# A change to a kernel

A Trainium2 kernel in raw Bass. Each change is traced through the code before it is run; then its result is given, and at the end why.

## The inputs

The reference program's inputs, by name, type and shape:

~~~text
x: float32 [16, 256, 128]
ctx_1024: float32 [16, 64, 128]
fside_BxSxS2_0: float32 [16, 256, 64]
mask_BxS2_ik0: int32 [16, 64]
mask_1x1xSxS2_ik0: int32 [1, 1, 256, 64]
mask_SxS2_bk1: bool [256, 64]
mask_BxS2_bf0: bool [16, 64]
g_xattn: float32 [4]
g_ffn: float32 [4]
L0_xattn_Wq_w: float32 [128, 128]
L0_xattn_Wq_b: float32 [128]
L0_xattn_Wk_w: float32 [128, 128]
L0_xattn_Wk_b: float32 [128]
L0_xattn_Wv_w: float32 [128, 128]
L0_xattn_Wv_b: float32 [128]
L0_xattn_Wo_w: float32 [128, 128]
L0_xattn_Wo_b: float32 [128]
L0_ffn_gate_w: float32 [8, 128]
L0_ffn_W1: float32 [8, 128, 512]
L0_ffn_b1: float32 [8, 512]
L0_ffn_W2: float32 [8, 512, 128]
L0_ffn_b2: float32 [8, 128]
L0_ffn_sW1: float32 [128, 512]
L0_ffn_sb1: float32 [512]
L0_ffn_sW2: float32 [512, 128]
L0_ffn_sb2: float32 [128]
L1_xattn_w_q: float32 [128, 128]
L1_xattn_b_q: float32 [128]
L1_xattn_w_k: float32 [128, 128]
L1_xattn_b_k: float32 [128]
L1_xattn_w_v: float32 [128, 128]
L1_xattn_b_v: float32 [128]
L1_xattn_w_o: float32 [128, 128]
L1_xattn_b_o: float32 [128]
L1_ffn_weight: float32 [128, 128]
L2_xattn_Wq: float32 [128, 128]
L2_xattn_bq: float32 [128]
L2_xattn_Wk: float32 [128, 128]
L2_xattn_bk: float32 [128]
L2_xattn_Wv: float32 [128, 128]
L2_xattn_bv: float32 [128]
L2_xattn_Wo: float32 [128, 128]
L2_xattn_bo: float32 [128]
L2_ffn_w_gate: float32 [128, 16]
L2_ffn_w_noise: float32 [128, 16]
L2_ffn_W1: float32 [16, 128, 256]
L2_ffn_b1: float32 [16, 256]
L2_ffn_W2: float32 [16, 256, 128]
L2_ffn_b2: float32 [16, 128]
L3_xattn_Wq: float32 [128, 128]
L3_xattn_bq: float32 [128]
L3_xattn_Wk: float32 [128, 128]
L3_xattn_bk: float32 [128]
L3_xattn_Wv: float32 [128, 128]
L3_xattn_bv: float32 [128]
L3_xattn_Wo: float32 [128, 128]
L3_xattn_bo: float32 [128]
L3_ffn_switch_w: float32 [128, 8]
L3_ffn_switch_b: float32 [8]
L3_ffn_w1: float32 [8, 128, 512]
L3_ffn_b1: float32 [8, 512]
L3_ffn_w2: float32 [8, 512, 128]
L3_ffn_b2: float32 [8, 128]
~~~

## The kernel

This version passes the check below. Parts that the changes do not touch are left out, as marked.

~~~python
from contextlib import ExitStack
import numpy as np
import concourse.bass as bass
from concourse import mybir
ALU = mybir.AluOpType
ACT = mybir.ActivationFunctionType
AXX = mybir.AxisListType.X
AXXY = mybir.AxisListType.XY
F32 = mybir.dt.float32
I32 = mybir.dt.int32
U32 = mybir.dt.uint32
U8 = mybir.dt.uint8
P = 128
B, S, SK, D = 16, 256, 64, 128
NH, DK = 16, 8
NT = B * S // P
# ... lines 17 to 19 left out
QT = S // P
GH = 4
NG = NH // GH
NP = NH // 2
LAYERS = 4
E0, F0 = 8, 512
CHOICES = (2, 1)
# ... lines 27 to 41 left out
NB = (LAYERS - 1) * B
NU = NB * QT
NV = 2 * DK + 2
VW = B * NP * NV
NS = 6
RT3 = 5 * HT * E0 + 2 * (HT // 2 + HT) * E0
AHEAD = 2
FIRST, FINAL = -4, NB + 6
# ... lines 50 to 54 left out
class Stage:
    def __init__(self, std=None, xn=None, xt=None, xnT=None, xs=None, kept=None, xa=None, ctx=None, kraw=None, vraw=None, kv=None, qp=None, qT=None, kblk=None, vblk=None, scores=None, mx=None, sub=None,
                 t=None, pT=None, o=None, attnT=None, y=None, x=None, esc=None, esum=None, erec=None, prob=None,
# ... lines 58 to 60 left out
        self.scores, self.mx, self.sub, self.t, self.pT, self.o = scores, mx, sub, t, pT, o
# ... lines 62 to 68 left out
ATT_STEPS = dict(kraw=B, vraw=B, kv=B, qp=B, qT=B, kblk=B, vblk=B, scores=B, mx=NT, sub=NT, esc=NT, esum=NT, erec=NT, prob=NT,
                 t=2 * NT, pT=2 * NT, o=NT, attnT=NT, y=NT, x=NT)
FFN_NAMES = "up act y x dup dact dy copied xgt xgT ye ix"
def build(nc, ins, out, sorted_x, sorted_y, sorted_z, token_y):
    ctx = ExitStack()
    with ctx:
# ... lines 75 to 82 left out
        ctxz = sb("ctxz", [P, (2 * B + 1) * SK])
        ident = sb("ident", [P, P])
        hmask = sb("hmask", [P, GH, SK])
# ... lines 86 to 90 left out
        bkm = sb("bkm", [P, LAYERS - 1, GH])
# ... lines 92 to 98 left out
        bias1 = sb("bias1", [P, B, QT, SK])
        bias2 = sb("bias2", [P, QT, SK])
        bias3 = sb("bias3", [P, B, QT, SK])
        mk1 = bias3[:, 0:B // 2].rearrange("p b t k -> p (b t k)").bitcast(I32).rearrange("p (b k) -> p b k", b=B)
        mk2 = sb("mk2", [P, QT, SK], I32)
        mk3 = sb("mk3", [P, QT, SK], U8)
        kp3 = sb("kp3", [P, B, SK], U8)
        pen3 = sb("pen3", [P, QT, SK])
# ... lines 107 to 127 left out
        kblk = sb("kblk", [P, 2, GH, SK])
# ... lines 129 to 131 left out
        pT = sb("pT", [P, 2, NP, P])
# ... lines 133 to 146 left out
        hs = pT[:, 0].rearrange("p a q -> p (a q)").rearrange("p (s f n) -> p s f n", s=2, f=F0 // P)
        yb = pT[:, 1].rearrange("p a q -> p (a q)").rearrange("p (s n) -> p s n", s=2)
        pen1, pkp = (xrows[:, k * NT // 4:(k + 1) * NT // 4, :].rearrange("p t d -> p (t d)").rearrange("p (b k) -> p b k", b=B) for k in range(2))
# ... lines 150 to 152 left out
        pTf = pT[:].rearrange("p s a q -> p (s a q)")
# ... lines 154 to 181 left out
        yslots = [late[:, k * CT:(k + 1) * CT] for k in range(3)] + [pT[:, 1].rearrange("p a q -> p (a q)")[:, k * CT:(k + 1) * CT] for k in range(2)]
# ... lines 183 to 198 left out
        psM = pb("psM")
        psO = pb("psO", (P, 2, 512))
        psV, psB, psY = psO[:, 0, :], psO[:, 1, :], psM[:]
# ... lines 202 to 209 left out
        FF = [Stage(**stages(f"ffn{n}", dict.fromkeys(names.split(), 0), 1)[0])
# ... lines 211 to 219 left out
        s_t, s_pT, s_pv = sem("probs_turned"), sem("probs_turned_kept"), sem("values_weighted")
        s_oT, s_oN, s_rc, s_on = sem("sums_kept"), sem("outputs_turned"), sem("sums_inverted"), sem("outputs_scaled")
        s_ont, s_onT, s_y, s_res = sem("heads_turned"), sem("heads_kept"), sem("projected"), sem("attention_added")
        s_qp, s_qT, s_s, s_kv = sem("queries"), sem("queries_kept"), sem("scores"), sem("keys_values_kept")
# ... lines 224 to 228 left out
        s_bx, s_b2 = sem("attention_bias_added"), sem("expert_bias_added")
        s_full, s_free = sem("shared_bank_filled"), sem("shared_bank_read")
# ... lines 231 to 248 left out
        def tile_of(b, qt):
            return b * QT + qt
# ... lines 251 to 309 left out
        def _(sp_):
# ... lines 311 to 336 left out
                sp_.dma_start(w1[:, e], ins["w10"][e]).then_inc(ld["ffn0"], 16)
                sp_.dma_start(w2[:, e], ins["w20"][e].rearrange("(c p) h -> p c h", p=P)).then_inc(ld["ffn0"], 16)
            sp_.dma_start(mk1, ins["mk1"].partition_broadcast(P)).then_inc(ld["mask"], 16)
            sp_.dma_start(mk2[:], ins["mk2"].rearrange("(t p) k -> p t k", p=P)).then_inc(ld["mask"], 16)
            sp_.dma_start(mk3[:], ins["mk3"].rearrange("(t p) k -> p t k", p=P)).then_inc(ld["mask"], 16)
            sp_.dma_start(kp3[:], ins["kp3"].partition_broadcast(P)).then_inc(ld["mask"], 16)
            sp_.dma_start(bias1[:], ins["bias1"].rearrange("b (t p) k -> p b t k", p=P)).then_inc(ld["mask"], 16)
            sp_.dma_start(token[:], ins["token"]).then_inc(ld["blank"], 16)
            for h in range(2):
                sp_.dma_start(sorted_z[h], ins["blank"]).then_inc(ld["blank"], 16)
            sp_.dma_start(wq4[:], ins["wq4"]).then_inc(ld["ffn1"], 16)
            for e in range(E2):
                sp_.dma_start(w21[:, e], ins["w12"][e]).then_inc(ld["ffn2"], 16)
                sp_.dma_start(w22[:, e], ins["w22"][e].rearrange("(c p) h -> p c h", p=P)).then_inc(ld["ffn2"], 16)
            sp_.dma_start(b21[:], ins["b21"]).then_inc(ld["ffn2"], 16)
            sp_.dma_start(b22[:], ins["b22"].partition_broadcast(P)).then_inc(ld["ffn2"], 16)
            sp_.wait_ge(s_setup, 2)
            with sp_.Fori(0, ROWS // CT) as g:
                sp_.dma_start(sorted_x[bass.ds(g * CT, CT), :].rearrange("(t p) d -> p t d", p=P), zeros.rearrange("p (t d) -> p t d", t=CH)).then_inc(ld["zero"], 16)
# ... lines 356 to 362 stand in the diff
                sp_.dma_start(b2[:, 0:E0], ins["b23"].partition_broadcast(P)).then_inc(ld["ffn3"], 16)
                last_moe_sync(sp_)
            for c0, c1 in ((0, NC // 2), (NC // 2, NC // 2 + 2), (NC // 2 + 2, NC - 1), (NC - 1, NC)):
                sp_.wait_ge(*FF[3].x(c1))
                sp_.dma_start(out[c0 * CT:c1 * CT].rearrange("(t p) d -> p t d", p=P), x[:, c0 * CH:c1 * CH, :]).then_inc(s_out, 16)
            sp_.wait_ge(s_out, 4 * 16)
        def statistics(n, tile, count):
            for t in range(count):
                nc.vector.bn_stats(st[:, bass.ds(tile + t, 1), :], x[:, bass.ds(tile + t, 1), :]).then_inc(s_bn1 if n == 2 else s_stat, 1)
        def ln_vector(dve, n):
            q = LN[n]
            if n == 0:
                for h in range(2):
                    dve.wait_ge(ld[f"x{h}"], 16)
                    statistics(0, h * HT, HT)
            dve.wait_ge(s_stat, (LN_PLACE[n] + 1) * NT)
            even, odd = st[:, :, 0:3], st[:, :, 3:6]
            v, y, a, b_ = (vr[:, k] for k in range(4))
# ... lines 381 to 424 left out
        def units(unit, tail):
            for k in range(NT + tail):
                unit(k, k // QT, k // QT % 2, k % QT, k)
# ... lines 428 to 462 left out
        def known(k, low, high=NT + 2):
            return k is None or low <= k < high
        def att_tensor(pe, l):
# ... lines 466 to 468 left out
            def keys_values(b, s):
                nc.tensor.matmul(psM[:, S:S + SK], wat[:, l, 1, :], ctxz[:, bass.ds(b * 2 * SK + SK, SK)], start=True, stop=True)
                for h in range(2):
                    at = S + SK + h * D // 2
                    mm = nc.tensor.matmul(psM[:, at:at + D // 2], ctxz[:, b * 2 * SK + (1 - h) * SK:b * 2 * SK + (3 - h) * SK],
                                          wat[:, l, 2, h * D // 2:(h + 1) * D // 2], start=True, stop=True)
                mm.then_inc(q.kv.sem, 1)
            def scores(b, s, first):
# ... lines 477 to 480 left out
                for g in range(NG):
                    r = slice(32 * g, 32 * g + 32)
                    for qt in range(QT):
# ... lines 484 to 486 left out
            def transpose_rows(u, j, h, first):
                if not first:
                    pe.wait_ge(*q.pT(2 * u + h))
# ... lines 490 to 493 left out
            def times_values(u, s, qt, h):
                pe.wait_ge(*q.pT(2 * u + h + 1))
                for g in (2 * h, 2 * h + 1):
                    for pp in range(2):
                        a = 2 * g + pp
                        mm = nc.tensor.matmul(psO[32 * g:32 * g + 32, qt, 0:P], vblk[:, s, a, :], pT[:, qt, a, :],
# ... lines 500 to 502 left out
            def unit(u, b, s, qt, k):
                j = 2 * s + qt
                last_s = s if qt else 1 - s
                if turned_at(k - 1) is not None:
# ... lines 507 to 510 left out
                if qt == 0 and known(k, 0, NT - 2 * QT):
# ... lines 512 to 524 left out
                if turned_at(k) is not None:
                    pe.wait_ge(*q.pT(min(2 * u + 2, 2 * NT)))
# ... lines 527 to 530 left out
                if k == NT - 2 * QT:
                    pe.wait_ge(*q.vraw(B))
                    pe.wait_ge(*q.qT(B))
                if k >= NT - 2 * QT:
                    router_logits(pe, k - (NT - 2 * QT))
                if qt == 0 and known(k, 0, NT - 2 * QT):
# ... lines 537 to 558 left out
            for k in range(NT + 2):
                unit(k, k // QT, k // QT % 2, k % QT, k)
        def att_scalar(act, l):
# ... lines 562 to 574 left out
            def evac_rows(u, qt, h):
                act.wait_ge(*q.t(2 * u + h + 1))
                nc.scalar.activation(pT[:, qt, 4 * h:4 * h + 4, :].rearrange("p a q -> p (a q)"), psT[:, :], ACT.Copy).then_inc(q.pT.sem, 1)
# ... lines 578 to 580 left out
            def unit(u, b, s, qt, k):
                evac_rows(u, qt, 0)
                if qt == 0 and known(k, 0, NT - 2 * QT):
# ... lines 584 to 588 left out
                if turned_at(k) is not None:
# ... lines 590 to 625 left out
        def att_vector(dve, l, norm_chunk):
            q = AT[l]
            def score_rows(u, b, j, first, early):
# ... lines 629 to 631 left out
                nc.vector.tensor_reduce(mx[:, j, :], src.rearrange("p g (h k) -> p k g h", h=GH), AXXY, ALU.max).then_inc(q.mx.sem, 1)
# ... lines 633 to 635 left out
                for e in range(2):
                    op = nc.vector.tensor_tensor(sp[:, j, e * S * 2:(e + 1) * S * 2].rearrange("p (k g h) -> p k g h", g=NG // 2, h=GH),
                                                 src[:, 2 * e:2 * e + 2].rearrange("p g (h k) -> p k g h", h=GH),
                                                 mx[:, j, :].rearrange("p (k a c) -> p k a c", a=1, c=1).broadcast_to([P, SK, NG // 2, GH]),
# ... lines 640 to 687 left out
        def att_gpsimd(pool, l):
            q = AT[l]
            def keys(b, s, early):
# ... lines 691 to 693 left out
                nc.gpsimd.tensor_tensor(kblk[:, s, :, :], kraw[:, s, :].rearrange("p (a k) -> p a k", a=1).broadcast_to([P, GH, SK]),
# ... lines 695 to 710 left out
            def unit(u, b, s, qt, k):
                j = 2 * s + qt
                if qt == 0 and known(k, 0, NT - 2 * QT):
                    keys(b + 2, s, False)
                if qt == 1 and known(k, 0, NT - QT):
# ... lines 716 to 720 left out
                if spread_at(k) is not None:
                    spread_chunk(pool, spread_at(k))
            for b in range(2):
                keys(b, b, True)
# ... lines 725 to 874 left out
        def route_parts(dve, h):
# ... lines 876 to 888 left out
            def choose():
                dve.wait_ge(s_free, turn["logits", 2 * NC + (h + 1) * (NC // 2) - 1] + 1)
# ... lines 891 to 896 left out
            def rank():
# ... lines 898 to 900 left out
                dve.wait_ge(s_full, turn["rank", h] + 1)
# ... lines 902 to 905 left out
                nc.vector.tensor_tensor(cnt, ps[:, 0], upto[:, src, hh - 1:hh + HT - 1], ALU.add).then_inc(s_free, 1)
# ... lines 907 to 910 left out
            def place_rows():
# ... lines 912 to 915 left out
                dve.wait_ge(s_free, turn["rank", h] + 1)
# ... lines 917 to 1050 left out
        def moe_scalar(act, r, keep_last=None):
# ... lines 1052 to 1066 left out
            for g in range(GROUPS[r]):
                for t in range(group_size(r, g)):
                    j = first_tile(r, g) + t
                    gelu(j)
                    if r == 0 and KEYS_TILE < j <= KEYS_TILE + GH:
# ... lines 1072 to 1100 left out
        def moe_vector(dve, r, take_last=None, choose_second=None, rank_second=None, place_second=None, second_gates=None):
# ... lines 1102 to 1115 left out
            def output_of_one(g, t):
                n = group_size(1, g)
                dve.wait_ge(*q.y(first_tile(1, g) + t + 1))
                if t == 0:
                    dve.wait_ge(*q.copied(first_tile(1, g) + n))
                    dve.wait_ge(s_ys[g % YS], scattered(g % YS, g))
                nc.vector.tensor_tensor(yslots[g % YS][:, t * P:(t + 1) * P], moe_out[1][:, (first_tile(1, g) + t) % 2, t * P:(t + 1) * P], b2copy[:, g % 2, t, :], ALU.add).then_inc(q.ye.sem, 1)
            def outputs(g):
                s, n = g % 2, group_size(r, g)
                dve.wait_ge(*q.y(first_tile(r, g) + n))
                dve.wait_ge(*q.copied(first_tile(r, g) + n))
                if r:
                    if g >= YS:
                        dve.wait_ge(s_ys[g % YS], scattered(g % YS, g))
                    nc.vector.tensor_tensor(yslots[g % YS][:, 0:n * P], moe_out[r][:, s, 0:n * P], b2copy[:, s, 0:n].rearrange("p t d -> p (t d)"), ALU.add).then_inc(q.ye.sem, 1)
                    return
                if g > 1:
                    dve.wait_ge(s_st[r][s], g // 2 * 16)
                nc.vector.tensor_tensor(yb[:, s, 0:n * P], moe_out[r][:, s, 0:n * P], b2copy[:, s, 0:n].rearrange("p t d -> p (t d)"), ALU.add).then_inc(q.ye.sem, 1)
# ... lines 1135 to 1141 stand in the diff
            ahead = 4 if r else 3
            for j in range(ahead):
                copy_weights(j)
            if r:
                take_last()
                choose_second()
            n = GROUPS[r]
            m = n - (1 if r == 0 else 0) - NC // 2
            for g in range(n):
                if m <= g < m + NC // 2:
                    if r == 0 and g == m:
                        gates_vector(dve)
                    if r:
                        combine_last(dve, 0, g - m)
                    else:
                        combine(dve, 0, 0, g - m)
                if r and g >= SINGLE:
                    for t in range(group_size(r, g)):
                        for j in range(ahead, min(first_tile(r, g) + t + 4, TOTAL[r])):
# ... lines 1161 to 1176 left out
        def penalties(pool):
# ... lines 1178 to 1183 left out
            for qt in range(QT):
                nc.gpsimd.tensor_tensor(bias1[:, :, qt, :], bias1[:, :, qt, :], pen1, ALU.add).then_inc(s_pen, 1)
                nc.gpsimd.tensor_tensor(bias3[:, :, qt, :], pkp, pen3[:, qt, :].rearrange("p (a k) -> p a k", a=1).broadcast_to([P, B, SK]),
                                        ALU.add).then_inc(s_pen, 1)
            pool.wait_ge(s_pen, 8)
        def fetch(pool, r, c, part):
            nch = CHOICES[r]
            nt, s, k = CH * nch, c % 2, c // 2
            if k and part[0] == 0:
                pool.wait_ge(s_ga[r][s], k * nt * 16)
            if r == 0 and c >= NC // 2 and part[0] == 0:
                pool.wait_ge(*FF[0].x(NC + c - NC // 2 + 1))
            at = c * nt % NT
            for m in part:
                nc.gpsimd.indirect_dma_start(fetched[:, at + m, :], None, sorted_y[0:SHARED * CT if c < NC // 2 else TOTAL[0] * P], bass.IndirectOffsetOnAxis(rows[:, c * nt + m:c * nt + m + 1], 0)).then_inc(s_ga[r][s], 16)
# ... lines 1199 to 1203 left out
        def moe_gpsimd(pool, r):
# ... lines 1205 to 1215 left out
            for t in range(NT):
                for m in range(CHOICES[0]):
                    at = t * CHOICES[0] + m
                    nc.gpsimd.indirect_dma_start(sorted_x, bass.IndirectOffsetOnAxis(rows[:, at:at + 1], 0), xrows[:, t, :], None).then_inc(s_sc[0][t // HT], 16)
# ... lines 1220 to 1260 left out
        def setup_tensor(pe):
            pe.wait_ge(s_tw, 1)
            for l in range(1, LAYERS):
                at = psM[:, l * D:(l + 1) * D]
                nc.tensor.matmul(at, bvc[:, l - 1:l].broadcast_to([P, P]), wat[:, l, 3, :], start=True, stop=False)
                nc.tensor.matmul(at, ones1[:, :], bo[:, l, :], start=False, stop=True)
            nc.tensor.matmul(psM[:, 0:1], mmean[:, :], wab[:, 0:1], start=True, stop=True).then_inc(s_ws, 1)
        def setup_vector(dve):
# ... lines 1269 to 1275 left out
            at = 2 * (LAYERS - 1) + 1
            nc.vector.tensor_scalar(gc2[:, :], tg[:, LAYERS + 2:LAYERS + 3].broadcast_to([P, E2]), low * top, None, ALU.mult).then_inc(s_four, 1)
            dve.wait_ge(s_four, at + 1)
            nc.vector.tensor_scalar(gc2[:, 1:2], tg[:, LAYERS + 2:LAYERS + 3], top, None, ALU.mult).then_inc(s_four, 1)
            dve.wait_ge(s_four, at + 2)
# ... lines 1281 to 1283 left out
            for e in range(1, E2):
                dve.wait_ge(s_four, at + 2 + E2 + e)
                nc.vector.scalar_tensor_tensor(b2c[:], b22[:, e, :], gc2[:, e:e + 1], b2c[:], ALU.mult, ALU.add).then_inc(s_four, 1)
        FOUR_SET = 2 * (LAYERS - 1) + 1 + 2 + 1 + E2 + E2 - 1
        def layer(n):
            return 1 + n // B
        def query_norm(n):
            return (n + 4) // 2 if n % 2 == 0 and 0 <= (n + 4) // 2 < NB // 2 else None
        def ffn_norm(n):
            return (n - 4) // 2 if n % 2 == 0 and 0 <= (n - 4) // 2 < 3 * B // 2 else None
        def keys_at(n):
            return {-3: (1, 0), 0: (1, 1), 2: (2, 0), 4: (2, 1), 14: (3, 0), 16: (3, 1)}.get(n)
# ... lines 1296 to 1298 left out
        def combine_at(n):
            return n - 2 if 0 <= n - 2 < NC else None
# ... lines 1301 to 1304 left out
        def ternary_at(n):
            return (n - 7) // 2 if n % 2 and 0 <= (n - 7) // 2 < B // 2 else None
# ... lines 1307 to 1311 left out
        CLOSING, OWN_SHIFT = 2 * NC + NC // 2 - 1, NU - 2
        def quick(c):
            return c is not None and c > 2 * NC + 1
        def behind(c):
            return quick(c) and c != CLOSING
        def logits_at(n):
# ... lines 1318 to 1323 left out
            return c if c < 3 * NC and behind(c) else None
        def normalise_ffn(n):
            return ffn_norm(n) if quick(ffn_norm(n)) else None if quick(ffn_norm(n - 1)) else ffn_norm(n - 1)
        def turn_ffn(n):
            return ffn_norm(n - 1) if quick(ffn_norm(n - 1)) else None if quick(ffn_norm(n - 2)) else ffn_norm(n - 2)
        def scatter_at(n):
            return {NB - 2: range(0, 12), NB: range(12, 16)}.get(n)
        RANK_AT = NB - 4
        RANK_TILE, PLACE_TILE = 4, 7
        KEYS_TILE, FIRST_TILE, ROWS_TILE = 58, 67, 69
        turn = {("keys", 1, 0): 0, ("query", 0): 1}
        normed = {("query", 0): 0}
        for n in range(FIRST, FINAL):
            if logits_at(n) is not None and not quick(logits_at(n)):
                turn["logits", logits_at(n)] = len(turn)
            for kind, c in (("query", query_norm(n - 1)), ("ffn", turn_ffn(n))):
                if c is not None and not (kind == "ffn" and behind(c)) and (kind, c) != ("query", 0):
                    normed[kind, c] = len(normed)
                    turn[kind, c] = len(turn)
            if keys_at(n) and keys_at(n) != (1, 0):
                turn[("keys",) + keys_at(n)] = len(turn)
            if values_at(n):
                turn[("values",) + values_at(n)] = len(turn)
            if quick(logits_at(n)):
                turn["logits", logits_at(n)] = len(turn)
            if behind(turn_ffn(n)):
                normed["ffn", turn_ffn(n)] = len(normed)
                turn["ffn", turn_ffn(n)] = len(turn)
            if ternary_at(n) is not None:
                turn["ternary", ternary_at(n)] = len(turn)
            if down_at(n) is not None:
                turn["down", down_at(n)] = len(turn)
            if combine_at(n) is not None:
                turn["fetched", combine_at(n)] = len(turn)
            if n == RANK_AT:
                turn["rank", 0] = len(turn)
        turn["rank", 1] = len(turn)
        def precomputed(kind, c):
            return kind == "query" and c < NC // 2
        inverse = {}
        for n in range(FIRST, FINAL):
            count = len(set(inverse.values()))
            for kind, c in (("query", query_norm(n)), ("ffn", ffn_norm(n))):
                if c is not None and not precomputed(kind, c):
                    inverse[kind, c] = count
        def inverted(n):
            chunks = sorted(c % NC for c in (query_norm(n), ffn_norm(n)) if c is not None)
            return slice(chunks[0], chunks[-1] + 1, max(chunks[-1] - chunks[0], 1)), len(chunks)
        place = {}
        for n in range(FIRST, FINAL):
            both = [(kind, c) for kind, c in (("query", query_norm(n)), ("ffn", ffn_norm(n))) if c is not None]
            for use in both:
                place[use] = sorted(c % NC for _, c in both).index(use[1] % NC)
        def vals(l, b, p):
            at = (b * NP + p) * NV
            return valsZ[l][:, at:at + 32]
        def keysof(l):
            return keysZ[l].rearrange("p (b j k) -> p b j k", b=B, j=GH)
        def normed_rows(use):
            kind, c = use
            if kind == "ffn" and c >= 2 * NC:
# ... lines 1385 to 1388 left out
        def early_keys_tensor(pe):
            pe.wait_ge(s_four, FOUR_SET)
            nc.tensor.matmul(psY, wat[:, 1, 1, :], ctx3[:, 1:1 + B:2, :], start=True, stop=True).then_inc(s_full, 1)
        def early_keys_scalar(act, j):
            if j == 0:
                act.wait_ge(s_full, turn["keys", 1, 0] + 1)
            op = nc.scalar.activation(keysof(1)[:, 0:8, j, :], psY.rearrange("p (b k) -> p b k", b=8), ACT.Identity, bias=bkm[:, 0, j:j + 1], scale=hmask[:, j, 0:1])
            if j == GH - 1:
                op.then_inc(s_free, 1)
        def early_norm_scalar(act, tiles):
            if tiles[0] == 0:
                act.wait_ge(s_first, 1)
            for t in tiles:
                op = nc.scalar.activation(normed_rows(("query", 0))[:, t, :], x[:, t, :], ACT.Identity, bias=lnb0[:, 0, t:t + 1], scale=lnr0[:, 0, t:t + 1])
            if tiles[-1] == CH - 1:
                op.then_inc(s_xn, 1)
        def early_rows_tensor(pe):
            pe.wait_ge(s_xn, 1)
            pe.wait_ge(s_free, turn["query", 0])
            for t in range(CH):
                mm = nc.tensor.transpose(psY[:, t * P:(t + 1) * P], normed_rows(("query", 0))[:, t, :], ident[:])
            mm.then_inc(s_full, 1)
        def early_rows_scalar(act):
            act.wait_ge(s_full, turn["query", 0] + 1)
            nc.scalar.activation(xq[0], psY, ACT.Copy).then_inc(s_free, 1)
        def stream_tensor(pe):
            def take_bank(use):
                if turn[use]:
                    pe.wait_ge(s_free, turn[use])
            def keys(l, h):
                take_bank(("keys", l, h))
                nc.tensor.matmul(psB, wat[:, l, 1, :], ctx3[:, 1 + h * B:1 + (h + 1) * B:2, :], start=True, stop=True).then_inc(s_full, 1)
            def values(l, g):
# ... lines 1422 to 1424 left out
                mm.then_inc(s_full, 1)
            def norm_rows(use):
                pe.wait_ge(s_xn, normed[use] + 1)
                take_bank(use)
                for t in range(CH):
                    mm = nc.tensor.transpose(psB[:, t * P:(t + 1) * P], normed_rows(use)[:, t, :], ident[:])
                mm.then_inc(s_full, 1)
            def logits(c):
                pe.wait_ge(s_free, turn["ffn", c] + 1)
# ... lines 1434 to 1436 left out
                mm.then_inc(s_full, 1)
            def ranks(h):
# ... lines 1439 to 1442 left out
                nc.tensor.matmul(psB[:, HT * E0:2 * HT * E0], onesm[:, :], oh, start=True, stop=True).then_inc(s_full, 1)
            def queries(n):
                pe.wait_ge(s_free, turn["query", n // 2] + 1)
                if n > AHEAD + 2:
                    pe.wait_ge(s_res, n - AHEAD - 2)
                nc.tensor.matmul(psY[:, 0:S], wat[:, layer(n), 0, :], xq[n // 2 % 2][:, n % 2 * S:n % 2 * S + S], start=True, stop=True).then_inc(s_qp, 1)
            def scores(n):
                pe.wait_ge(s_qT, n + 1)
                pe.wait_ge(s_free, turn["keys", layer(n), n % B // 8] + 1)
                if n:
                    pe.wait_ge(s_add, 2 * n)
                if up_at(n - AHEAD) is not None:
                    pe.wait_ge(s_relu, 4 * (up_at(n - AHEAD) + 1))
                kb = keysof(layer(n))
                for qt in range(QT):
                    for g in range(NG):
                        r = slice(32 * g, 32 * g + 32)
                        mm = nc.tensor.matmul(psS[:, g, qt * 256:qt * 256 + 256], qTs[r, n % 2, qt * P:(qt + 1) * P],
                                              kb[r, n % B].rearrange("p j k -> p (j k)"), start=True, stop=True)
                mm.then_inc(s_s, 1)
            def turn_probs(u, h):
                if h == 0:
                    pe.wait_ge(s_shift, u + 1)
                if u or h:
                    pe.wait_ge(s_pT, 2 * u + h)
                for i in range(4):
# ... lines 1469 to 1487 stand in the diff
                pe.wait_ge(s_oT, n + 1)
                for k in range(4):
                    mm = nc.tensor.transpose(psV[:, k * P:(k + 1) * P], oTs[:, k * P:(k + 1) * P], ident[:])
# ... lines 1491 to 1505 stand in the diff
            def ternary(c):
                pe.wait_ge(s_free, turn["ffn", c] + 1)
                take_bank(("ternary", c))
                for t in range(CH):
                    mm = nc.tensor.matmul(psB[:, t * P:(t + 1) * P], xf[c % 2][:, t * P:(t + 1) * P], wq4[:], start=True, stop=True)
                mm.then_inc(s_full, 1)
            def four_up(i, n):
                c = B // 2 + i // 2
                pe.wait_ge(s_free, turn["ffn", c] + 1)
                pe.wait_ge(s_add, min(2 * (n + AHEAD), NU))
                if i:
                    pe.wait_ge(s_relu, 4 * i)
                for k in range(4):
                    e, f = 2 * (i % 2) + k // 2, k % 2
                    nc.tensor.matmul(psS[:, k, :], w21[:, e, f * P:(f + 1) * P], xf[c % 2], start=True, stop=True).then_inc(s_up, 1)
            def four_down(i):
                pe.wait_ge(s_relu, 4 * i + 4)
                take_bank(("down", i))
                for t in range(CH):
                    for k in range(4):
                        e, f = 2 * (i % 2) + k // 2, k % 2
                        mm = nc.tensor.matmul(psB[:, t * P:(t + 1) * P], fourT[:, i % 2, k, t * P:(t + 1) * P], w22[:, e, f, :], start=(k == 0), stop=(k == 3))
                mm.then_inc(s_full, 1)
            for n in range(FIRST, NB + 3):
                if n == 1 - AHEAD:
# ... lines 1531 to 1552 stand in the diff
                    turn_probs(2 * n + 1, 0)
                if keys_at(n) and keys_at(n) != (1, 0):
                    keys(*keys_at(n))
                if values_at(n):
                    values(*values_at(n))
                if quick(logits_at(n)):
                    logits(logits_at(n))
                if behind(turn_ffn(n)):
                    norm_rows(("ffn", turn_ffn(n)))
                if ternary_at(n) is not None:
                    ternary(ternary_at(n))
                if down_at(n) is not None:
                    four_down(down_at(n))
                if n == RANK_AT:
                    ranks(0)
                if 0 <= n < NB:
# ... lines 1569 to 1576 stand in the diff
                norm_rows(("ffn", 3 * NC - 1))
            def logits_of_last(pe):
                logits(3 * NC - 1)
            def ranks_of_second(pe):
# ... lines 1581 to 1592 stand in the diff
                for e in range(2):
                    op = nc.scalar.activation(at[:, :, :, e * DK:(e + 1) * DK], psB.rearrange("p (b e a d) -> p e b a d", b=4, e=2, d=DK)[:, e],
                                              ACT.Copy, scale=sel[:, e:e + 1])
                op.then_inc(s_free, 1)
# ... lines 1597 to 1603 stand in the diff
                nc.scalar.activation(pT[:, u % 2, 4 * h:4 * h + 4, :].rearrange("p a q -> p (a q)"), psT[:, :], ACT.Exp).then_inc(s_pT, 1)
            def keep_queries(n):
                act.wait_ge(s_qp, n + 1)
                if n > 1:
# ... lines 1608 to 1614 stand in the diff
            def keep_heads(n):
                act.wait_ge(s_ont, n + 1)
                if n:
                    act.wait_ge(s_y, n)
                nc.scalar.activation(onT, psY[:, S:2 * S], ACT.Copy).then_inc(s_onT, 1)
            def keep_normed(use):
                act.wait_ge(s_full, turn[use] + 1)
                nc.scalar.activation((xq if use[0] == "query" else xf)[use[1] % 2], psB, ACT.Copy).then_inc(s_free, 1)
            def normalise(use):
                c, m, k = use[1] % NC, normed[use], place[use]
                if m > 1:
                    act.wait_ge(s_full, turn[[v for v in normed if normed[v] == m - 2][0]] + 1)
                to = normed_rows(use)
                if precomputed(*use):
                    act.wait_ge(s_first, 1)
                    scale, bias = lnr0[:, c], lnb0[:, c]
                else:
                    act.wait_ge(s_rstd, inverse[use] + 1)
                    scale, bias = lnr[:, k], lnb[:, k]
                for t in range(CH):
                    op = nc.scalar.activation(to[:, t, :], x[:, c * CH + t, :], ACT.Identity, bias=bias[:, t:t + 1], scale=scale[:, t:t + 1])
                op.then_inc(s_xn, 1)
            def scale_fetched(k):
                use, cc, first = turn["fetched", k], k // 2, NT // 2 + 2 * k
                act.wait_ge(s_free, use)
                act.wait_ge(s_ga[0][cc % 2], (NC // 4 + cc // 2 + 1) * CHOICES[0] * CH * 16)
                for i in range(CHOICES[0]):
                    for t in (first, first + 1):
                        at = i * S + (t - first) * P
                        op = nc.scalar.activation(psB[:, at:at + P], fetched[:, (t - NT // 2) * CHOICES[0] + i, :], ACT.Copy, scale=pw[:, i, t:t + 1])
                op.then_inc(s_full, 1)
            def four_relu(i, k):
                act.wait_ge(s_up, 4 * i + k + 1)
                if k == 0 and i > 1:
                    act.wait_ge(s_full, turn["down", i - 2] + 1)
                e, f = 2 * (i % 2) + k // 2, k % 2
                nc.scalar.activation(fourT[:, i % 2, k, :], psS[:, k, :], ACT.Relu, bias=b21[:, e, f:f + 1]).then_inc(s_relu, 1)
            act.wait_ge(s_four, FOUR_SET)
# ... lines 1653 to 1687 stand in the diff
                    normalise(("ffn", normalise_ffn(n)))
                if n == NB + 2:
                    gates_scalar(act, 0)
            def keep_last(act):
                keep_normed(("ffn", 3 * NC - 1))
            return keep_last
        def stream_vector(dve):
            def add_bias(u):
                n, qt = divmod(u, QT)
                l, b = layer(n), n % B
                dve.wait_ge(s_s, n + 1)
                if u >= NS:
                    dve.wait_ge(s_t, 2 * (u - NS) + 2)
                bias = bias2[:, qt, :] if l == 2 else (bias1 if l == 1 else bias3)[:, b, qt, :]
                nc.vector.tensor_tensor(ring[:, u % NS, :].rearrange("p (g h k) -> p g h k", g=NG, h=GH),
                                        psS[:, :, qt * 256:(qt + 1) * 256].rearrange("p g (h k) -> p g h k", h=GH),
                                        bias.rearrange("p k -> p () () k").broadcast_to([P, NG, GH, SK]), ALU.add).then_inc(s_add, 1)
            def row_max(u):
                dve.wait_ge(s_add, u + 1)
# ... lines 1707 to 1714 left out
            def scale_outputs(n):
                dve.wait_ge(s_oN, n + 1)
                groups = psV.rearrange("p (a c) -> p a c", c=32)
# ... lines 1718 to 1723 left out
            def add_attention(n):
                l, b = layer(n), n % B
                dve.wait_ge(s_y, n + 1)
                dve.wait_ge(s_bx, n // 2 + 1)
                xt = x[:, QT * b:QT * b + QT, :].rearrange("p a d -> p (a d)")
                nc.vector.scalar_tensor_tensor(xt, psY[:, 0:S], tg[:, l:l + 1], xt, ALU.mult, ALU.add).then_inc(s_res, 1)
                dve.wait_ge(s_res, n + 1)
                for t in range(QT * b, QT * b + QT):
                    nc.vector.bn_stats(st[:, t, :], x[:, t, :]).then_inc(s_bnf, 1)
            def take_logits(c):
                use, t = turn["logits", c], c % (NC // 2) * CH
                dve.wait_ge(s_full, use + 1)
                nc.vector.tensor_tensor(rt3[(c - 2 * NC) // (NC // 2)][:, 0, t:t + CH, :], psB[:, 0:CH * E0].rearrange("p (t e) -> p t e", e=E0),
                                        swb[:, :].rearrange("p e -> p () e").broadcast_to([P, CH, E0]), ALU.add).then_inc(s_free, 1)
            def combine_part(k):
                use, first = turn["fetched", k], NT // 2 + 2 * k
                xt = x[:, first:first + 2, :].rearrange("p a d -> p (a d)")
                dve.wait_ge(s_full, use + 1)
                nc.vector.tensor_tensor(xt, psB[:, 0:S], xt, ALU.add).then_inc(s_part, 1)
                dve.wait_ge(s_part, k + 1)
                nc.vector.tensor_tensor(xt, psB[:, S:2 * S], xt, ALU.add).then_inc(s_free, 1)
                dve.wait_ge(s_free, use + 1)
# ... lines 1746 to 1750 left out
            def add_ternary(c):
                use = turn["ternary", c]
                dve.wait_ge(s_full, use + 1)
                xt = x[:, CH * c:CH * c + CH, :].rearrange("p a d -> p (a d)")
                nc.vector.scalar_tensor_tensor(xt, psB, tg[:, LAYERS + 1:LAYERS + 2], xt, ALU.mult, ALU.add).then_inc(s_free, 1)
                dve.wait_ge(s_free, use + 1)
                query_stats(c)
            def add_four(i):
                use, c = turn["down", i], i // 2
                dve.wait_ge(s_full, use + 1)
                dve.wait_ge(s_b2, c + 1)
                xt = x[:, CH * c:CH * c + CH, :].rearrange("p a d -> p (a d)")
                nc.vector.tensor_tensor(xt, psB, xt, ALU.add).then_inc(s_free, 1)
                if i % 2:
                    dve.wait_ge(s_free, use + 1)
                    query_stats(c)
            dve.wait_ge(*FF[0].ye(GROUPS[0]))
            for keep in (valsA, valsB):
                nc.vector.memset(keep[:, VW:VW + 32 - NV], 0.0)
                nc.vector.tensor_copy(keep[:, 0:VW].rearrange("p (a c) -> p a c", c=NV)[:, :, 2 * DK:NV],
                                      sel[:, :].rearrange("p e -> p () e").broadcast_to([P, B * NP, 2])).then_inc(s_one, 1)
            dve.wait_ge(s_pen, 8)
            choose, rank, place_rows, gates = route_parts(dve, 0)
            for n in range(FIRST, NB + 4):
                if 0 <= 2 * (n + AHEAD) - 2 < NU:
                    add_bias(2 * (n + AHEAD) - 2)
                    add_bias(2 * (n + AHEAD) - 1)
                    if 2 * (n + AHEAD) - 2 >= OWN_SHIFT:
                        scale_outputs(n - 1)
                    row_max(2 * (n + AHEAD) - 2)
                    if 2 * (n + AHEAD) - 2 >= OWN_SHIFT:
                        own_shift(2 * (n + AHEAD) - 2)
                if 0 <= 2 * (n + AHEAD) - 1 < NU:
                    row_max(2 * (n + AHEAD) - 1)
                    if 2 * (n + AHEAD) - 1 >= OWN_SHIFT:
                        own_shift(2 * (n + AHEAD) - 1)
                if logits_at(n) is not None and not quick(logits_at(n)):
                    take_logits(logits_at(n))
                if 0 <= n - 1 < NB and 2 * (n + AHEAD) - 2 != OWN_SHIFT:
                    scale_outputs(n - 1)
                if ternary_at(n) is not None:
                    add_ternary(ternary_at(n))
                if down_at(n) is not None:
# ... lines 1794 to 1796 left out
                if 0 <= n - 2 < NB:
                    add_attention(n - 2)
                if combine_at(n) is not None:
                    combine_part(combine_at(n))
# ... lines 1801 to 1810 left out
                if n == NB + 3:
# ... lines 1812 to 1815 left out
        def stream_gpsimd(pool):
# ... lines 1817 to 1834 left out
            for n in range(FIRST, FINAL):
                cq, cf = query_norm(n), ffn_norm(n)
                lastq, lastf = query_norm(n - 1), ffn_norm(n - 2)
                if cq is not None:
                    pool.wait_ge(*((s_bn1, CH * (cq + 1)) if cq < NC else (s_bnq, CH * (cq - NC + 1))))
                if cf is not None:
                    pool.wait_ge(s_bnf, CH * (cf + 1))
                if cq is not None and cq >= NC // 2 or cf is not None:
                    spread(n, ("query", cq) if cq is not None else ("ffn", cf))
                if 0 <= 2 * (n + AHEAD) - 2 < OWN_SHIFT:
                    shift(2 * (n + AHEAD) - 2)
                if lastf is not None and NC <= lastf < 2 * NC:
                    add_row(("ffn", lastf), b2c[:], s_b2)
                if lastq is not None:
                    add_row(("query", lastq), bx[:, layer(2 * lastq) - 1, :], s_bx)
                if 0 <= 2 * (n + AHEAD) - 1 < OWN_SHIFT:
                    shift(2 * (n + AHEAD) - 1)
                if n == 1 - AHEAD:
# ... lines 1853 to 1856 left out
                if scatter_at(n) is not None:
# ... lines 1858 to 1919 left out
def kernel(**inputs):
# ... lines 1921 to 1929 left out
    spaced = np.zeros((P, 2 * B + 1, SK), np.float32)
    spaced[:, 1::2] = T(a["ctx_1024"].reshape(B * SK, D)).reshape(P, B, SK)
    spaced = spaced.reshape(P, -1)
    head = np.arange(P) // DK % GH
    blank = np.zeros((ROWS3, ZW), np.float32)
    blank[:, D] = (HT * P + np.arange(ROWS3)).astype(np.int32).view(np.float32)
    data = {
        "x": a["x"].reshape(B * S, D),
        "ctxz": spaced,
        "ident": np.eye(P, dtype=np.float32),
        "hmask": np.repeat((head[:, None] == np.arange(GH)).astype(np.float32)[:, :, None] / np.float32(np.sqrt(DK)), SK, 2).astype(np.float32),
# ... lines 1941 to 1975 left out
    out = nc.dram_tensor("out_dram", (B * S, D), F32, kind="ExternalOutput").ap()
    sorted_x, sorted_y = (nc.dram_tensor(name, (rows, D), F32, kind="Internal").ap() for name, rows in (("sorted_x", ROWS), ("sorted_y", TOTAL[0] * P)))
    sorted_z = [nc.dram_tensor(f"sorted_z{half}", (ROWS3, ZW), F32, kind="Internal").ap() for half in range(2)]
    token_y = [nc.dram_tensor(f"token_y{half}", (HT * P + ROWS3, D), F32, kind="Internal").ap() for half in range(2)]
    build(nc, ins, out, sorted_x, sorted_y, sorted_z, token_y)
    r = run_bass_kernel_spmd(nc, [{k + "_dram": v for k, v in data.items()}], core_ids=[0])
    return r.results[0]["out_dram"].reshape(B, S, D)
~~~

## The check

Each version is built for the chip and then run in the instruction-level simulator with its race detector on. The run must end, and the outputs must be finite and agree with the reference within bounds. A version can fail by a data race, a semaphore race, a deadlock, NaN or inf, wrong values, a read of memory that it has not written, or a refusal by the build. The simulator fills memory that was never written with NaN and refuses most reads of bytes that still belong to an earlier tile.

## Change 1, to the kernel above

~~~diff
--- before.py
+++ after.py
@@ -356,7 +356,7 @@
             if LAST > 1:
                 moe_sync(sp_)
             if LAST > 7:
-                sp_.wait_ge(s_pv, 2 * B * QT)
+                sp_.wait_ge(s_pv, 2 * B)
                 for e in range(E0):
                     sp_.dma_start(w1[:, e], ins["w13"][e]).then_inc(ld["ffn3"], 16)
                     sp_.dma_start(w2[:, e], ins["w23"][e].rearrange("(c p) h -> p c h", p=P)).then_inc(ld["ffn3"], 16)
@@ -1135,7 +1135,7 @@
             if r:
                 dve.wait_ge(ld["ffn3"], (2 * E0 + 1) * 16)
                 dve.wait_ge(s_t, 2 * NU)
-                dve.wait_ge(s_pv, NU)
+                dve.wait_ge(s_pv, NB)
             else:
                 dve.wait_ge(*q.x(NC))
                 dve.wait_ge(ld["ffn0"], (2 * (E0 + 1) + 1) * 16)
@@ -1469,19 +1469,18 @@
                     p = 4 * h + i
                     mm = nc.tensor.transpose(psT[:, i * P:(i + 1) * P], ring[:, u % NS, p * P:(p + 1) * P], ident[:])
                 mm.then_inc(s_t, 1)
-            def weigh_values(u):
-                n, qt = divmod(u, QT)
-                pe.wait_ge(s_pT, 2 * u + 2)
+            def weigh_values(n):
+                pe.wait_ge(s_pT, 4 * n + 4)
                 pe.wait_ge(s_free, turn["values", layer(n), n % B // 4] + 1)
-                if u == 0:
+                if n == 0:
                     pe.wait_ge(s_one, 2)
-                if qt == 0 and n:
+                else:
                     pe.wait_ge(s_on, n)
+                sums = psV.rearrange("p (t h q) -> p t h q", t=QT, h=2)
                 for half in range(2):
                     for r in range(4):
                         p = 4 * half + r
-                        at = (QT * qt + half) * P
-                        mm = nc.tensor.matmul(psV[32 * r:32 * r + 32, at:at + P], vals(layer(n), n % B, p), pT[:, qt, p, :],
+                        mm = nc.tensor.matmul(sums[32 * r:32 * r + 32, :, half, :], vals(layer(n), n % B, p), pT[:, :, p, :],
                                               start=True, stop=True, tile_position=(0, 32 * r))
                 mm.then_inc(s_pv, 1)
             def turn_outputs(n):
@@ -1491,15 +1490,15 @@
                 mm.then_inc(s_oN, 1)
             def turn_heads(n):
                 pe.wait_ge(s_on, n + 1)
-                if n + 2 + AHEAD < NB:
-                    pe.wait_ge(s_qT, n + AHEAD + 3)
-                else:
-                    pe.wait_ge(s_res, n)
                 for qt in range(QT):
                     mm = nc.tensor.transpose(psY[:, S + qt * P:S + (qt + 1) * P], on[:, qt * P:(qt + 1) * P], ident[:])
                 mm.then_inc(s_ont, 1)
             def project(n):
                 pe.wait_ge(s_onT, n + 1)
+                if n + 2 + AHEAD < NB:
+                    pe.wait_ge(s_qT, n + AHEAD + 3)
+                else:
+                    pe.wait_ge(s_res, n)
                 for qt in range(QT):
                     mm = nc.tensor.matmul(psY[:, qt * P:(qt + 1) * P], onT[:, qt * P:(qt + 1) * P], wat[:, layer(n), 3, :], start=True, stop=True)
                 mm.then_inc(s_y, 1)
@@ -1531,22 +1530,24 @@
                     pe.wait_ge(*FF[0].ye(GROUPS[0]))
                 if logits_at(n) is not None and not quick(logits_at(n)):
                     logits(logits_at(n))
+                if 0 <= n - 1 < NB:
+                    weigh_values(n - 1)
                 if 0 <= n < NB:
                     turn_probs(2 * n, 0)
                 if 0 <= n + AHEAD < NB:
                     queries(n + AHEAD)
-                if 0 <= 2 * n - 1 < NU:
-                    weigh_values(2 * n - 1)
+                if query_norm(n - 1):
+                    norm_rows(("query", query_norm(n - 1)))
+                elif turn_ffn(n) is not None and not behind(turn_ffn(n)):
+                    norm_rows(("ffn", turn_ffn(n)))
                 if 0 <= n < NB:
                     turn_probs(2 * n, 1)
+                if query_norm(n - 1) and turn_ffn(n) is not None and not behind(turn_ffn(n)):
+                    norm_rows(("ffn", turn_ffn(n)))
                 if 0 <= n - 2 < NB:
                     turn_heads(n - 2)
                 if 0 <= n - 1 < NB:
                     turn_outputs(n - 1)
-                if query_norm(n - 1):
-                    norm_rows(("query", query_norm(n - 1)))
-                if turn_ffn(n) is not None and not behind(turn_ffn(n)):
-                    norm_rows(("ffn", turn_ffn(n)))
                 if up_at(n) is not None:
                     four_up(up_at(n), n)
                 if 0 <= n < NB:
@@ -1569,8 +1570,6 @@
                     turn_probs(2 * n + 1, 1)
                 if 0 <= n - 2 < NB:
                     project(n - 2)
-                if 0 <= 2 * n < NU:
-                    weigh_values(2 * n)
                 if 0 <= n + AHEAD < NB:
                     scores(n + AHEAD)
             def norm_of_last(pe):
@@ -1581,12 +1580,14 @@
                 ranks(1)
             return norm_of_last, logits_of_last, ranks_of_second
         def stream_scalar(act):
-            def keep_keys(l, h):
-                act.wait_ge(s_full, turn["keys", l, h] + 1)
-                for j in range(GH):
+            def keep_keys(l, h, part):
+                if part[0] == 0:
+                    act.wait_ge(s_full, turn["keys", l, h] + 1)
+                for j in part:
                     op = nc.scalar.activation(keysof(l)[:, h * 8:h * 8 + 8, j, :], psB.rearrange("p (b k) -> p b k", b=8), ACT.Identity,
                                               bias=bkm[:, l - 1, j:j + 1], scale=hmask[:, j, 0:1])
-                op.then_inc(s_free, 1)
+                if part[-1] == GH - 1:
+                    op.then_inc(s_free, 1)
             def keep_values(l, g):
                 act.wait_ge(s_full, turn["values", l, g] + 1)
                 at = valsZ[l][:, 0:VW].rearrange("p (b a c) -> p b a c", b=B, c=NV)[:, g * 4:(g + 1) * 4]
@@ -1597,7 +1598,7 @@
             def keep_probs(u, h):
                 act.wait_ge(s_t, 2 * u + h + 1)
                 if h == 0 and u > 1:
-                    act.wait_ge(s_pv, u - 1)
+                    act.wait_ge(s_pv, u // QT)
                 if h == 0 and u == 1:
                     for s in range(2):
                         act.wait_ge(s_st[0][s], GROUPS[0] // 2 * 16)
@@ -1608,7 +1609,7 @@
                     act.wait_ge(s_s, n - 1)
                 nc.scalar.activation(qTs[:, n % 2, :], psY[:, 0:S], ACT.Identity, bias=bqk[:, layer(n), 0:1]).then_inc(s_qT, 1)
             def keep_outputs(n):
-                act.wait_ge(s_pv, 2 * n + 2)
+                act.wait_ge(s_pv, n + 1)
                 if n:
                     act.wait_ge(s_oN, n)
                 nc.scalar.activation(oTs[:], psV, ACT.Copy).then_inc(s_oT, 1)
@@ -1653,35 +1654,37 @@
             for n in range(FIRST, NB + 3):
                 if 0 <= n < NB:
                     keep_probs(2 * n, 0)
-                if 0 <= n + AHEAD < NB:
-                    keep_queries(n + AHEAD)
                 if 0 <= n - 1 < NB:
                     keep_outputs(n - 1)
                 if 0 <= n < NB:
                     keep_probs(2 * n, 1)
-                if 0 <= n - 2 < NB:
-                    keep_heads(n - 2)
                 if query_norm(n - 1):
                     keep_normed(("query", query_norm(n - 1)))
                 if turn_ffn(n) is not None and not behind(turn_ffn(n)):
                     keep_normed(("ffn", turn_ffn(n)))
                 if 0 <= n < NB:
                     keep_probs(2 * n + 1, 0)
+                if 0 <= n + AHEAD < NB:
+                    keep_queries(n + AHEAD)
+                if 0 <= n - 2 < NB:
+                    keep_heads(n - 2)
                 if behind(turn_ffn(n)):
                     keep_normed(("ffn", turn_ffn(n)))
                 if up_at(n) is not None:
                     for k in range(4):
                         four_relu(up_at(n), k)
                 if keys_at(n) and keys_at(n) != (1, 0):
-                    keep_keys(*keys_at(n))
+                    keep_keys(*keys_at(n), range(GH // 2))
                 if values_at(n):
                     keep_values(*values_at(n))
+                if 0 <= n < NB:
+                    keep_probs(2 * n + 1, 1)
+                if keys_at(n) and keys_at(n) != (1, 0):
+                    keep_keys(*keys_at(n), range(GH // 2, GH))
+                if combine_at(n) is not None:
+                    scale_fetched(combine_at(n))
                 if normalise_ffn(n) is not None and not quick(normalise_ffn(n)):
                     normalise(("ffn", normalise_ffn(n)))
-                if combine_at(n) is not None:
-                    scale_fetched(combine_at(n))
-                if 0 <= n < NB:
-                    keep_probs(2 * n + 1, 1)
                 if query_norm(n):
                     normalise(("query", query_norm(n)))
                 if quick(normalise_ffn(n)):
~~~

### Trace

1. Hunks in order.
- Sync: the wait on `s_pv` before the `w1`/`w2` loads goes from `2 * B * QT` to `2 * B`.
- `moe_vector`: the `s_pv` wait goes from `NU` to `NB`.
- `weigh_values` takes a batch `n` instead of a unit. It waits for `s_pT` 4n+4, writes `sums[..., :, half, :]` in psV and reads `pT[:, :, p, :]`.
- `turn_heads` loses its `s_qT`/`s_res` waits, and `project` gains them (bank psY = psM).
- PE loop: `weigh_values(n - 1)` comes first, and `norm_rows` (psB) moves around `turn_probs(2n, 1)`. The late `weigh_values(2 * n)` is gone.
- `keep_keys` is split in parts, with `s_free` on the last part. `keep_probs` waits for `s_pv` u//QT, and `keep_outputs` for n+1.
- ACT loop: `keep_queries` and `keep_heads` go after `keep_probs(2n+1, 0)`. The second half of the keys, `scale_fetched` and a normalise go after `keep_probs(2n+1, 1)`.

2. Counts of `s_pv`. There is now one increment per batch, NB = 48 in all. Old 2·16·2 = 64 units is 32 batches, which is the new 2·B. Old NU = 96 units is 48 batches. `keep_outputs(n)` needs both tiles of n, hence n+1. `keep_probs(2n, 0)` overwrites pT[:, 0], last read by `weigh_values(n-1)`, and waits for `s_pv` n; u = 2n+1 waits for n too. u = 2 waits for 1 and u = 95 for 47. All agree. Further waits on `s_pv` in parts left out cannot be seen.

3. Shapes. psV is [P, 512] viewed as (t 2, h 2, q 128). The column start of (t, half) is (2t+half)·128, the same as the old `at`. The output is 32 × 2 × 128 = 256 columns in one bank, and the moving operand is 128 × 2 × 128, also 256. Output partitions 32r stay with column tiles (0, 32r). Every matmul has `start=True`; the second half's start clears bits only, and nothing accumulates afterwards. Legal and equal in value.

4. Can `weigh_values(n-1)` at the head of PE's trip n hang? It waits for `s_pT` 4n, the last `keep_probs` of trip n-1, and for `s_on` n-1, which is `scale_outputs(n-2)` in DVE's trip n-1. Trip 0 has none. Trip 1 waits for `s_pT` 4, `s_one` 2 and the values. Trip 48 waits for 192 and 47. ACT's `keep_probs(2n, 0)` needs `s_pv` n, which this call gives before `turn_probs(2n, 0)`. No cycle.

5. `norm_rows` before `turn_probs(2n, 1)`: the bank turns it waits for belong to trips up to n-1, or to ACT's earlier work. When both chunks fall in one trip, the ffn rows come after `turn_probs(2n, 1)`. ACT keeps the query rows only after `keep_probs(2n, 1)`, which that transpose feeds, so the order matches.

6. The split keys. The second half, with its `s_free`, follows `keep_probs(2n+1, 1)`, which waits for `s_t` 4n+4. On PE, `values`, `four_down` and others stand before `turn_probs(2n+1, 1)` and take psB through `s_free`. Would a bank use in the same trip as keys (0, 2, 4, 14, 16) hang? Ternary is at odd n only; quick logits and `behind` start near n = 40. `values_at` and `down_at` are left out. `values_at` sharing a trip with keys would be a cycle, and that cannot be settled here. `scale_fetched` at n = 2 comes after the keys' second half on ACT, and PE does not wait for it inside that trip.

7. psY in a middle trip, n = 10. PE: `queries(12)` writes psY[:, 0:256] after `s_res` 8, so `add_attention(7)` has read its columns. Then `turn_heads(8)` writes psY[:, 256:512]. Can ACT's `keep_queries(12)` read the same bank meanwhile? ACT first passes `keep_probs(21, 0)`, which waits for `s_t` 43. That transpose is issued after `turn_heads(8)`, and the Trainium skill's TensorE page has matmuls complete in program order. So the read follows. `project(8)` waits for `s_qT` 13, that is `keep_queries(12)`. `queries(13)` then waits for `s_res` 9. The middle is ordered.

8. psY in the tail, where n + AHEAD ≥ 48 and no `queries` is issued. At n = 46 the old `turn_heads(44)` waited for `s_res` 44. Now only `pe.wait_ge(s_on, n + 1)` remains, 45 here. DVE's trip 45 runs `scale_outputs(44)` and only then `add_attention(43)`, which reads `psY[:, 0:S]`. So `s_on` 45 says nothing of that read. Does another PE wait cover it? `scores(47)` waits for `s_add` 94, which is earlier on DVE. `turn_probs(92, 0)` waits for `s_shift` 93, from row maxima before `scale_outputs(44)`. `s_pT` comes from ACT, which does not wait for `s_res`. The new `s_res` wait in `project(44)` comes after the transposes.

9. The same at n = 49. `project(46)` ends PE's trip 48. In trip 49 there is no `weigh_values`, `turn_probs` or `queries`; chunk 22 is `behind` and comes later. The next work is `turn_heads(47)`, waiting for `s_on` 48. DVE's `scale_outputs(47)` follows `turn_outputs(47)`, which was issued before `project(46)`, so it may be finished already. `add_attention(46)` starts on `s_y` 47, the completion of `project(46)`. DVE then reads psY[:, 0:256] while PE writes psY[:, 256:512], with nothing between them. Whether quick logits add a wait in trip 48 does not matter, since they precede `project(46)`.

10. Are disjoint columns harmless? psY is 512 fp32 columns, one 2 KiB bank, and both accesses cover all partitions. The Trainium skill's PSUM page says that a TensorE write and a VectorE read in one bank and quadrant collide even at disjoint columns, with an error and wrong reads. The bytes that `project` overwrites are protected by its moved wait; the bank is not.

11. qTs, oTs and onT: `keep_queries(n+2)` keeps its `s_s` wait, `keep_outputs` its `s_oN` wait and `keep_heads` its `s_y` wait. Their later places on ACT lie before the PE consumers `scores` and `project`, so no cycle appears.

12. Weighing. Counts, shapes and the steady loop hold. The unseen `values_at` leaves a possible hang. The definite fault in the printed lines is the tail: `turn_heads(44)` to `turn_heads(47)` may write psY's bank while DVE's `add_attention` reads it, closest at n = 49. The forecast is a PSUM bank conflict, with the doubt whether the detector counts disjoint columns.

Verdict before the run: it fails with a data race (chance of passing: 40 in 100).

### Result

The version failed with a data race.

~~~text
PsumBankConflict: PSUM bank conflict (core 0): PE WRITE(psM) and the earlier DVE READ(psM) both use PSUM bank 5, partitions 0-31, and nothing orders them: the earlier instruction is DVE instruction #1310 and engine PE is only synchronized with DVE instructions through #1309.
Prior Instruction I-14461 : DVE TensorScalarPtr wait:S[attention_bias_added]>=22 out=[dt.float32@x_set+2816:[[4096, 128], [1, 256]]] in=[dt.float32@psM_set:[[512, 128], [1, 256]], dt.float32@tg_set+3:[[8, 128], [1, 1]], dt.float32@x_set+2816:[[4096, 128], [1, 256]]] op0=AluOpType.mult reverse0=False op1=AluOpType.add reverse1=False apply_transpose=False is_tensor_scalar_addr=False is_scalar_tensor_tensor=True is_tensor_tensor_scan=False negate_second_output=False  update:S[attention_added]++1
Current Instruction I-6246 :  PE Matmult wait:S[outputs_scaled]>=45 out=[dt.float32@psM_set+256:[[512, 128], [1, 128]]] in=[dt.float32@ident_set:[[128, 128], [1, 128]], dt.float32@vraw_set:[[256, 128], [1, 128]]] start_tensor_calc=True stop_tensor_calc=True is_transpose=True tile_size=(128, 128) tile_position=(0, 0) 
~~~

## Trying a fix

Step 8 found it. `attention_bias_added` >= 22 and `x_set+2816` (b = 11) are DVE's `add_attention(43)`, instruction #1310; `outputs_scaled` >= 45 is PE's `turn_heads(44)`, writing `psM_set+256` in bank 5. The tail needs `s_res` n before the transposes; `project` is too late.

~~~diff
--- before.py
+++ after.py
@@ -1491,4 +1491,6 @@
             def turn_heads(n):
                 pe.wait_ge(s_on, n + 1)
+                if n + 2 + AHEAD >= NB:
+                    pe.wait_ge(s_res, n)
                 for qt in range(QT):
                     mm = nc.tensor.transpose(psY[:, S + qt * P:S + (qt + 1) * P], on[:, qt * P:(qt + 1) * P], ident[:])
@@ -1498,6 +1500,4 @@
                 if n + 2 + AHEAD < NB:
                     pe.wait_ge(s_qT, n + AHEAD + 3)
-                else:
-                    pe.wait_ge(s_res, n)
                 for qt in range(QT):
                     mm = nc.tensor.matmul(psY[:, qt * P:(qt + 1) * P], onT[:, qt * P:(qt + 1) * P], wat[:, layer(n), 3, :], start=True, stop=True)
~~~

For n = 44 to 47 the transposes now follow `add_attention(n - 1)`, and `project(n)` inherits that order. That read depends on `project(n - 1)`, issued one trip earlier, so the wait closes no cycle. Before 44, `queries(n + 4)` already waits for `s_res` n, and the moved `s_qT` wait stays in `project`. The run reached the tail, which weighs against an early hang; a later hidden fault in the last round remains the main risk. Chance of passing: 87 in 100.

The patched version passed the check.

The run confirms that `s_res` n before the transposes closes the tail conflict, and that `s_qT` can stay in `project`, with `keep_queries` late on ACT; the patched version was not run on a chip. It cures the fault. It gives up the tail overlap of `turn_heads(n)`, and of PE's work between it and `project(n)`, with `add_attention(n - 1)`, for n = 44 to 47. The two hunks were not tested apart.

## Why change 1 failed

The rule is in the message and in the Trainium skill's PSUM page: two engines in one bank and quadrant conflict, disjoint columns included. Before the change `turn_heads` held `pe.wait_ge(s_res, n)` itself in the trips where no `queries` is issued. By that page a chip is harmed if the accesses overlap in time: an error and wrong data read.

The trace in hindsight. The forecast was right. Step 8 decided it and named the reported pair; step 10 gave the bank rule, and the message settles step 12's doubt about disjoint columns. Step 11 is false: "Their later places on ACT" includes `keep_outputs`, which still stands between `keep_probs(2n, 0)` and `keep_probs(2n, 1)`; its consumer is `turn_outputs`, not `scores` or `project`. Step 5 rests on the left-out `logits_at`: non-quick logits of trip n take their bank turn before that trip's rows. Step 6's possible cycle rests on the left-out `values_at` and `down_at`. The patched version keeps the split keys and finished, so no such cycle arises there. Step 7's order for the middle holds: the patched version keeps it and passed. Step 9's later pair, `turn_heads(47)` against `add_attention(46)`, was not reported; the restored wait covers it.

To carry over. When a wait moves from one matmul group to a later one because their columns differ, check every other engine's access to any column of the same PSUM bank in the quadrants that the group writes. Check it also in the last trips, where a neighbouring instruction that carried an equivalent wait is no longer issued.
